# A change to a kernel

A Trainium2 kernel in raw Bass. Each change is traced through the code before it is run; then its result is given, and at the end why.

## The inputs

From the reference program:

~~~python
kernel_name = 'mk_gnn_resnorm_d1_gnn_r64_a62aba'
_drawn_inputs = setup_inputs
def setup_inputs(seed: int=0):
    np.random.seed(seed)
    _w = jnp.asarray
    def _rec_inputs():
        import jax
        import jax.numpy as jnp
        _gk = jax.random.key(seed)
        x = -0.0003713 + 1 * jax.random.normal(jax.random.fold_in(_gk, 1), (100000, 128), jnp.float32)
        src = jax.random.randint(jax.random.fold_in(_gk, 2), (50000,), 0, 100000, jnp.int32)
        dst = jnp.minimum((100000 * jax.random.uniform(jax.random.fold_in(_gk, 3), (50000,)) ** 2.0).astype(jnp.int32), 99999)
        _o = jnp.argsort(dst, stable=True)
        src = src[_o]
        dst = dst[_o]
        edge_attr_64 = 0.000155561 + 1.00019 * jax.random.normal(jax.random.fold_in(_gk, 11), (50000, 64), jnp.float32)
        return (x, src, dst, edge_attr_64)
    x, src, dst, edge_attr_64 = _rec_inputs()
    def _L0_gnn_setup():
        import jax, jax.numpy as jnp
        import numpy as np
        N, E, D, ED = (100000, 9375, 128, 64)
        RMS_EPS = 1.1920929e-07
        DEG_POWER = 0.5
        key = jax.random.key(seed)
        ks = jax.random.split(key, 12)
        s = 0.05
        return {'x': jax.random.normal(ks[0], (N, D), jnp.float32), 'edge_index': jax.random.randint(ks[1], (2, E), 0, N, jnp.int32), 'edge_attr': jax.random.normal(ks[2], (E, ED), jnp.float32), 'W1n': jax.random.normal(ks[3], (D, D), jnp.float32) * s, 'b1n': jnp.zeros((D,), jnp.float32), 'W2n': jax.random.normal(ks[4], (D, D), jnp.float32) * s, 'b2n': jnp.zeros((D,), jnp.float32), 'W1e': jax.random.normal(ks[5], (ED, D), jnp.float32) * s, 'b1e': jnp.zeros((D,), jnp.float32), 'W2e': jax.random.normal(ks[6], (D, D), jnp.float32) * s, 'b2e': jnp.zeros((D,), jnp.float32), 'gin_eps': jnp.float32(0.0), 'rms_w': jnp.ones((D,), jnp.float32)}
    _L0_gnn_all = _L0_gnn_setup()
    _L0_gnn_in = {k: v for k, v in _L0_gnn_all.items() if k in ('W1n', 'b1n', 'W2n', 'b2n', 'W1e', 'b1e', 'W2e', 'b2e', 'gin_eps', 'rms_w')}
    del _L0_gnn_all
    return {'x': x, 'src': src, 'dst': dst, 'edge_attr_64': edge_attr_64, 'L0_gnn_W1n': _L0_gnn_in['W1n'], 'L0_gnn_b1n': _L0_gnn_in['b1n'], 'L0_gnn_W2n': _L0_gnn_in['W2n'], 'L0_gnn_b2n': _L0_gnn_in['b2n'], 'L0_gnn_W1e': _L0_gnn_in['W1e'], 'L0_gnn_b1e': _L0_gnn_in['b1e'], 'L0_gnn_W2e': _L0_gnn_in['W2e'], 'L0_gnn_b2e': _L0_gnn_in['b2e'], 'L0_gnn_gin_eps': _L0_gnn_in['gin_eps'], 'L0_gnn_rms_w': _L0_gnn_in['rms_w']}
def setup_inputs(seed=0):
    import zlib
    import numpy as np
    out = dict(_drawn_inputs(seed))
    spreads = {'L0_gnn_b1n': (0.0, 0.413),
     'L0_gnn_b2n': (0.0, 0.1),
     'L0_gnn_b1e': (0.0, 2.0),
     'L0_gnn_b2e': (0.0, 2.0),
     'L0_gnn_rms_w': (1.0, 0.2)}
    factors = {'edge_attr_64': 6.833, 'L0_gnn_W1e': 6.826, 'L0_gnn_W2e': 5.415}
    for name, (base, spread) in spreads.items():
        noise = np.random.default_rng([zlib.crc32(name.encode()), seed]).standard_normal(out[name].shape)
        drawn = base * np.exp(spread * noise) if base else spread * noise
        out[name] = jnp.asarray(drawn.astype(out[name].dtype))
    for name, factor in factors.items():
        out[name] = (out[name] * factor).astype(out[name].dtype)
    return out
~~~

## The kernel

This version passes the check below. Parts that the changes do not touch are left out, as marked.

~~~python
import concourse.bass as bass
from concourse import mybir
from contextlib import ExitStack
class Count:
    def __init__(self, i, per, base):
        self.i, self.per, self.base = i, per, base
    def __add__(self, k):
        return Count(self.i, self.per, self.base + k)
    def __sub__(self, k):
        return Count(self.i, self.per, self.base - k)
    def __mul__(self, k):
        return Count(self.i, self.per * k, self.base * k)
    def __floordiv__(self, k):
        assert self.per % k == 0
        return Count(self.i, self.per // k, self.base // k)
    def value(self):
        return self.i * self.per + self.base
def build(nc, x, src, dst, edge_attr, W1n, b1n, W2n, b2n, W1e, b1e, W2e, b2e, gin_eps, rms_w, out):
    f32 = mybir.dt.float32
    bf16 = mybir.dt.bfloat16
    f16 = mybir.dt.float16
    i32 = mybir.dt.int32
    ALU = mybir.AluOpType
    ACT = mybir.ActivationFunctionType
    AXIS = mybir.AxisListType
    P = 128
    N, D = x.shape
    E, ED = edge_attr.shape
    RMS_EPS = 1.1920929e-07
    EPS_FLOOR = 1e-12
    LN_EPS = 1e-05
    TB = 4
    W = TB * P
    G, GB = 7, 14
    GT = GB * TB
    BATCHES = G * GB
    T = BATCHES * TB
    PAD = T * P - E
    PAD_P, PAD_K = PAD // GT, PAD % GT
    assert 0 < PAD < GT * P and PAD_K > 0 and PAD_P + 1 <= 16
    NO_NODE = 2 * N
    XS, XF = 40, 8
    SR = 4
    EB, ER = 2, 4
    LB = 4
    DR = 4
    TEMPS = 8
    SKIP = 1000000.0
    BIG = 65536.0
    RB = 4 * TB
    RELOADS = -(-T // RB)
    EARLY = 4
    HIGH = -(-N // P)
    assert HIGH % 2 == 0
    PICK = HIGH // 2
    DIGIT = 2048
    assert E < 65504 and (N + P) * 2 < 2 ** 24
    BN = 16
    ROWS = P * BN
    SPB = BN // TB
    BLOCKS = -(-N // ROWS)
    STEPS = SPB * BLOCKS
    STARTS = [max(N - ROWS * (i + 1), 0) for i in range(BLOCKS)]
    LAST_P = STARTS[-2] // BN
    assert STARTS[-2] % BN == 0 and 96 < LAST_P < P
    XR, AR = 4, 4
    RR, ZR = 4, 16
    OUT_LAG = 6
    OR = 4
    SPLIT = BLOCKS - 4
    LONE, ROUND = 34, SPB * XR
    BOTH = LONE + 3 * ROUND
    SA, SF = BOTH - 7, BOTH - 18
    agg_d = nc.dram_tensor("agg_scratch", (N + P, D), f32)
    agg_rows = agg_d[:, :]
    low_d = nc.dram_tensor("src_low_scratch", (T * P,), f16)
    ends_d = nc.dram_tensor("ends_scratch", (3 * G * P,), f32)
    sums_d = nc.dram_tensor("sums_scratch", (BATCHES * P, TB * D), f32)
    with ExitStack() as ctx:
        def sb(name, shape, dt=f32):
            return ctx.enter_context(nc.sbuf_tensor(name, shape, dt))
        def sem(name):
            return ctx.enter_context(nc.semaphore(name))
        def sems(name, n):
            return [sem(f"{name}{i}") for i in range(n)]
        ident = sb("ident", [P, P])
        iota_i = sb("iota_i", [P, HIGH], i32)
        iota_h = sb("iota_h", [P, HIGH], f16)
        ones_b = sb("ones_b", [P, P], bf16)
        w1e = sb("w1e", [ED, D])
# ... lines 91 to 108 left out
        last_f = sb("last_f", [1, G])
        starts_i = sb("starts_i", [1, BLOCKS], i32)
        starts_f = sb("starts_f", [1, BLOCKS])
        waits_f = sb("waits_f", [1, BLOCKS])
        waits_i = sb("waits_i", [1, BLOCKS], i32)
        counting = ctx.enter_context(ExitStack())
        def sb(name, shape, dt=f32):
            return counting.enter_context(nc.sbuf_tensor(name, shape, dt))
# ... lines 117 to 122 left out
        def sb(name, shape, dt=f32):
            return ctx.enter_context(nc.sbuf_tensor(name, shape, dt))
        reload = sb("reload", [P, 2, RB, D])
        scaled = sb("scaled", [P, SR, TB, D])
        joined = sb("joined", [P, G, D])
        tails = sb("tails", [P, G - 1, D])
        persistent, early = ctx, ctx.enter_context(ExitStack())
        def sb(name, shape, dt=f32):
            return early.enter_context(nc.sbuf_tensor(name, shape, dt))
# ... lines 132 to 169 left out
        def groups(a):
            return a.rearrange("p (r k) -> p r k", r=G)
# ... lines 172 to 174 left out
        def sb(name, shape, dt=f32):
            return digits.enter_context(nc.sbuf_tensor(name, shape, dt))
# ... lines 177 to 182 left out
        def sb(name, shape, dt=f32):
            return setting.enter_context(nc.sbuf_tensor(name, shape, dt))
# ... lines 185 to 187 left out
        def sb(name, shape, dt=f32):
            return early.enter_context(nc.sbuf_tensor(name, shape, dt))
# ... lines 190 to 196 left out
        def sb(name, shape, dt=f32):
            return persistent.enter_context(nc.sbuf_tensor(name, shape, dt))
        on = sb("on", [P, OR, BN, D])
# ... lines 200 to 220 left out
        ps = [ctx.enter_context(nc.psum_tensor(f"bank{i}", [P, 512], f32)) for i in range(8)]
# ... lines 222 to 281 left out
        reloaded = sems("reloaded", 2)
        scattered = sems("scattered", 2)
        tails_in = sem("tails_in")
        fin_summed = sem("fin_summed")
# ... lines 286 to 312 left out
        pool_passed = sem("pool_passed")
        on_main = sem("on_main")
        on_act = sem("on_act")
        on_late = sem("on_late")
        block = ctx.enter_context(nc.Block())
        def at(n):
            return n.value() if isinstance(n, Count) else n
        def need(eng, s, value):
            assert not isinstance(value, Count) or value.base > 0
            if not (isinstance(value, int) and value <= 0):
                eng.wait_ge(s, at(value))
        def run(eng, first, rounds, unroll, step):
            with eng.Fori(0, rounds) as i:
                for u in range(first, first + unroll):
                    step(Count(i, unroll, u), u)
            return first + rounds * unroll
        def apart(eng, passed):
            eng.sem_inc(passed, 1)
        def live(n, total):
            return not isinstance(n, int) or 0 <= n < total
        def column(a, t):
            return a[:, bass.ds(at(t), 1)]
        CONSTS = 9
        ZERO_FIRST, ZERO_MORE, ZERO_THEN = 8, 14, 20
        ZERO_AHEAD = len(agg_zeroed)
        ZERO_BLOCKS = N // ROWS
        ZERO_DMAS = ZERO_BLOCKS + 2
        ZERO_REST = (N + P - ZERO_BLOCKS * ROWS) // BN
        assert (N + P - ZERO_BLOCKS * ROWS) % BN == 0 and 112 < ZERO_REST < P
        SRC_REST, DST_LOADS, WEIGHTS = G - 2 + 3, G - 2 + 6, 8
        COUNTS = (0, 1, 6, 7)
        FIN_LAG = 6
        def of_edge(r, p=0, k=0):
            return (G - 1 - r) * GT * P - PAD + p * GT + k
        def runs_of(edges, at_edge, rows, n):
            return bass.AP(edges.tensor, at_edge, [[GT, rows], [1, n]])
        def stores(s, batches):
            return 16 * len(range(s, batches, SR))
        def scatters(q):
            return sum(t % GT < GT - 1 for k in range(q % 2, q, 2) for t in range(k * RB, min((k + 1) * RB, T)))
        def in_group_order(a, i):
            return a[STARTS[i]:STARTS[i] + ROWS, :].rearrange("(p c) d -> p c d", p=P)
        def late(B):
            return isinstance(B, int) and B >= BLOCKS - 2
        def scaled_steps(n, u, lag, near):
            if not isinstance(n, int) or n < STEPS + 4:
                return [(n - lag, u - lag)] if live(n - lag, STEPS) else []
            def reached(i):
                return min(STEPS + 4 - lag + 2 * (i - STEPS - 4), i - near)
            return [(m, m) for m in range(reached(n), min(reached(n + 1), STEPS))]
        def act_tiles(B):
            return (2, 3) if isinstance(B, int) and (SPLIT <= B < BLOCKS - 2 or B == BLOCKS - 1) else (3,)
        def main_tiles(B):
            return (0, 1) if isinstance(B, int) and B >= SPLIT else (0, 1, 2)
        def late_tiles(B):
            return (2,) if B == BLOCKS - 2 else (0, 1)
        MAIN = STEPS - SPB
        def place(m, u):
            B, w = m // SPB, u // SPB
            return B, w % XR, (w + 1) % AR, u % SPB * TB
        def store_step(eng, k):
            B, o, c = BLOCKS - 1, (BLOCKS - 1) % OR, k * TB
            eng.wait_ge(on_late, SPB + k + 1)
            eng.wait_ge(on_act, B * SPB + k + 1)
            rows = out[0:STARTS[-2], :].rearrange("(p c) d -> p c d", c=BN)
            eng.dma_start(rows[0:96, c:c + TB, :], on[0:96, o, c:c + TB, :]).then_inc(out_sent[o], 16)
            eng.dma_start(rows[96:LAST_P, c:c + TB, :], on[96:LAST_P, o, c:c + TB, :]).then_inc(out_sent[o], 16)
        @block.sync
        def _(sp):
            sp.dma_start(src_x[:, 0:GT], runs_of(src, of_edge(0), P, GT)).then_inc(src_first, 16)
            for r in range(1, G - 1):
                sp.dma_start(src_x[:, r * GT:(r + 1) * GT], runs_of(src, of_edge(r), P, GT)).then_inc(src_rest, 16)
# ... lines 385 to 392 left out
            def zero(first, last):
                for k in range(first, min(last, ZERO_BLOCKS)):
                    need(sp, agg_zeroed[k % ZERO_AHEAD], 16 * (k // ZERO_AHEAD))
                    sp.dma_start(agg_d[k * ROWS:(k + 1) * ROWS, :].rearrange("(p c) d -> p c d", p=P),
                                 zeros[:, :, :]).then_inc(agg_zeroed[k % ZERO_AHEAD], 16)
# ... lines 398 to 416 left out
            def row_loads(q):
                n = min(LB, BATCHES - q * LB) * W
                need(sp, picks_ready, (q - 1) * LB)
                sp.dma_start(lowq[:, q % 2, 0:n],
                             low_d[q * LB * W:q * LB * W + n].rearrange("(o c) -> o c", o=1).partition_broadcast(P)
                             ).then_inc(lowq_in[q % 2], 16)
            def edge_loads(c):
                s, r, k, n = c % ER, c * EB // GB, c * EB * TB % GT, EB * TB * ED
                def rows(lo, hi, skip):
                    sp.dma_start(ea[lo:hi, s, skip:, :].rearrange("p t d -> p (t d)"),
                                 bass.AP(edge_attr.tensor, of_edge(r, lo, k + skip) * ED,
                                         [[GT * ED, hi - lo], [1, n - skip * ED]])).then_inc(ea_in[s], 16)
                need(sp, eaT_done, (c - ER + 1) * EB)
                if r < G - 1:
                    rows(0, P, 0)
                else:
                    assert PAD_K == EB * TB
                    rows(PAD_P + (k == 0), P, 0)
            sp.wait_ge(low_out, 16)
# ... lines 436 to 445 left out
            for c in range(4, BATCHES // EB):
                edge_loads(c)
                if c % 2 == 0 and c // 2 * LB < BATCHES:
                    row_loads(c // 2)
            for s in range(SR):
# ... lines 451 to 453 left out
            def load_x(i):
                need(sp, z_ready, (i - XR + 1) * SPB)
                sp.dma_start(xn[:, i % XR, :, :], in_group_order(x, i)).then_inc(xn_in[i % XR], 16)
            def load_sums(i):
                joins = sp.value_load(waits_i[0:1, i:i + 1], min_val=16, max_val=16 * G)
                need(sp, cT_done, (i - AR + 1) * SPB)
                sp.wait_ge(fin_added, joins)
                sp.dma_start(ag[:, (i + 1) % AR, :, :], in_group_order(agg_d, i)).then_inc(ag_in[(i + 1) % AR], 16)
# ... lines 462 to 469 left out
            sp.wait_ge(msg_ready, BATCHES)
            for i in range(BLOCKS + OUT_LAG):
                if 2 <= i < BLOCKS:
                    load_sums(i)
                if XR <= i < BLOCKS:
                    load_x(i)
                C, o = i - OUT_LAG, (i - OUT_LAG) % OR
                if C == BLOCKS - 1:
                    for k in range(SPB // 2):
                        store_step(sp, k)
                elif C >= 0:
                    sp.wait_ge(on_main, (C + 1) * SPB)
                    sp.wait_ge(on_act, (C + 1) * SPB)
                    if late(C):
                        sp.wait_ge(on_late, SPB)
                    sp.dma_start(in_group_order(out, C), on[:, o, :, :]).then_inc(out_sent[o], 16)
            for o in range(OR):
                blocks = len(range(o, BLOCKS, OR))
                sp.wait_ge(out_sent[o], 16 * (blocks + (2 * SPB - 1) * int((BLOCKS - 1) % OR == o)))
        @block.gpsimd
        def _(pool):
# ... lines 491 to 501 left out
            COUNT_LEAD, MIX_LEAD = 16, 3
            def gather(b):
                if b == XS - TEMPS:
                    pool.wait_ge(lists_ready, 1)
                if b < XS - TEMPS:
                    need(pool, counted, min(BATCHES, b * TB - COUNT_LEAD))
                elif b < XS:
                    need(pool, m_done, b - (XS - TEMPS) - MIX_LEAD)
                else:
                    pool.wait_ge(msg_ready, b - XS + 1)
                if b * TB == GT:
                    pool.wait_ge(src_rest, 16 * SRC_REST)
                need(pool, xs_in[b % XF], b // XF * 16 * TB)
                for j in range(TB):
                    t = b * TB + j
                    pool.indirect_dma_start(out=xs[:, b % XS, j, :], out_offset=None, in_=x,
                                            in_offset=bass.IndirectOffsetOnAxis(ap=src_x[:, t:t + 1], axis=0)
                                            ).then_inc(xs_in[b % XF], 16)
            def refill(q):
                batches = min((q + 1) * RB, T) // TB
                for s in range(SR):
                    pool.wait_ge(stored[s], stores(s, batches))
                need(pool, scattered[q % 2], 16 * scatters(q))
                n = batches - q * RB // TB
                pool.dma_start(reload[:, q % 2, 0:n * TB, :].rearrange("p (b j) d -> p b (j d)", j=TB),
                               bass.AP(sums_d, q * P * RB * D, [[TB * D, P], [P * TB * D, n], [1, TB * D]])
                               ).then_inc(reloaded[q % 2], 16)
            def scatter(t):
                q, c = t // RB, t % RB
                if c == 0:
                    pool.wait_ge(reloaded[q % 2], 16 * (q // 2 + 1))
                if t % GT < GT - 1:
                    pool.indirect_dma_start(out=agg_rows,
                                            out_offset=bass.IndirectOffsetOnAxis(ap=sca_i[:, t:t + 1], axis=0),
                                            in_=reload[:, q % 2, c, :], in_offset=None,
                                            bounds_check=N - 1, oob_is_err=False).then_inc(scattered[q % 2], 16)
                if c == RB // 2 and q + 1 < RELOADS:
                    refill(q + 1)
            def join(r):
                q = ((r + 1) * GT - 1) // RB
                for k in (q, q - 1):
                    n = sum(t % GT < GT - 1 for t in range(k * RB, min((k + 1) * RB, (r + 1) * GT)))
                    pool.wait_ge(scattered[k % 2], 16 * (scatters(k) + n))
                pool.wait_ge(fin_scaled, r + 1)
                need(pool, fin_added, 16 * r)
                pool.indirect_dma_start(out=agg_rows, out_offset=bass.IndirectOffsetOnAxis(ap=fin_i[:, r:r + 1], axis=0),
                                        in_=joined[:, r, :], in_offset=None, bounds_check=N + P - 1,
                                        oob_is_err=True, compute_op=ALU.add).then_inc(fin_added, 16)
            for b in range(4):
                gather(b)
            pool.iota(low_i[:, :], pattern=[[P, 2]], base=0, channel_multiplier=1).then_inc(consts, 1)
            pool.iota(fin_no_i[:, :], pattern=[[1, 1]], base=N, channel_multiplier=1).then_inc(consts, 1)
            pool.iota(starts_i[:, :], pattern=[[-ROWS, BLOCKS]], base=N - ROWS, channel_multiplier=0).then_inc(consts, 1)
            pool.memset(ones_b[:, :], 1.0).then_inc(consts, 1)
            pool.memset(step_m[:, :], 0.0).then_inc(step_set, 1)
            pool.affine_select(out=low_m[:, :], in_=low_m[:, :], compare_op=ALU.is_gt, fill=0.0, base=0,
                               pattern=[[-1, P]], channel_multiplier=1).then_inc(step_set, 1)
            pool.affine_select(out=up_m[:, :], in_=up_m[:, :], compare_op=ALU.is_gt, fill=0.0, base=0,
                               pattern=[[1, P]], channel_multiplier=-1).then_inc(step_set, 1)
            for k, (fill, base) in enumerate(((0.5, 0), (-0.5, 1), (0.5, 1 - P))):
                pool.wait_ge(step_set, 3 + k)
                pool.affine_select(out=step_m[:, :], in_=step_m[:, :], compare_op=ALU.not_equal, fill=fill, base=base,
                                   pattern=[[-1, P]], channel_multiplier=1).then_inc(step_set, 1)
            for b in range(4, XS):
                gather(b)
            BEFORE, BESIDE, EARLY_AT = 10, 150, 300
            for b in range(XS, BATCHES):
                gather(b)
                if b == XS:
                    for k in range(ZERO_AHEAD):
                        pool.wait_ge(agg_zeroed[k], 16 * len(range(k, ZERO_DMAS, ZERO_AHEAD)))
                done, parts = max(b - XS - BEFORE, 0), BATCHES - XS - BEFORE
                if b == XS + BEFORE:
                    refill(0)
                for t in range(done * BESIDE // parts, (done + 1) * BESIDE // parts if b >= XS + BEFORE else 0):
                    scatter(t)
            for t in range(BESIDE, T):
                scatter(t)
                for r in range(G - 1):
                    if t == (EARLY_AT + r if r < EARLY else (r + 1) * GT + 30):
                        join(r)
            join(G - 1)
            def node_step(n, u):
                m, w = n - 6, u - 6
                if live(m, STEPS):
                    _, xsl, _, h = place(m, w)
                    pool.wait_ge(rms_ready, at(m + 1))
                    pool.wait_ge(z_ready, at(m - 1))
                    apart(pool, pool_passed)
                    for j in range(TB):
                        last = pool.tensor_scalar(xsc[:, w % 2, j, :], xn[:, xsl, h + j, :], rms[:, w % 4, j:j + 1], 1.0,
                                                  ALU.mult, ALU.mult)
                    last.then_inc(xsc_ready, 1)
                for m, w in scaled_steps(n, u, 18, 15):
                    if not SF <= w < MAIN:
                        continue
                    v, B, o, h = w % ZR, m // SPB, w // SPB % OR, w % SPB * TB
                    if h == 0:
                        pool.wait_ge(mean_ready, at(B + 1))
                        pool.wait_ge(rstd_ready, at(B + 1))
                        pool.wait_ge(out_sent[o], at(B // OR * 16))
                        apart(pool, pool_passed)
                    for j in main_tiles(B):
                        last = pool.tensor_scalar(on[:, o, h + j, :], z[:, v, j, :],
                                                  neg_mean[:, v // SPB, h + j:h + j + 1],
                                                  rstd[:, v // SPB, h + j:h + j + 1], ALU.add, ALU.mult)
                    last.then_inc(on_main, 1)
            node_step(BOTH - 1, BOTH - 1)
            pool.wait_ge(mean_ready, SF // SPB + 1)
            pool.wait_ge(rstd_ready, SF // SPB + 1)
            pool.wait_ge(on_main, SF)
            for n in range(run(pool, BOTH, 7, ROUND, node_step), STEPS + 15):
                node_step(n, n)
        @block.scalar
        def _(act):
            for r in range(1, G - 1):
                act.dma_start(dst_x[:, r, :], runs_of(dst, of_edge(r) - 1, P, GT + 2)).then_inc(dst_in, 16)
            act.wait_ge(dst_padded, 1)
            for lo, hi, n in ((0, 112, GT + 2), (112, P - 1, GT + 2), (P - 1, P, GT + 1)):
                act.dma_start(dst_x[lo:hi, 0, 0:n], runs_of(dst, of_edge(0, lo) - 1, hi - lo, n)).then_inc(dst_in, 16)
            for lo, hi in ((PAD_P + 1, PAD_P + 113), (PAD_P + 113, P)):
                act.dma_start(dst_x[lo:hi, G - 1, :], runs_of(dst, of_edge(G - 1, lo) - 1, hi - lo, GT + 2)).then_inc(dst_in, 16)
            act.dma_start(dst_x[PAD_P:PAD_P + 1, G - 1, PAD_K + 1:], runs_of(dst, 0, 1, GT - PAD_K + 1)).then_inc(dst_in, 16)
            act.wait_ge(consts, 4)
            act.activation(iota_h[:, :], iota_i[:, :], ACT.Copy).then_inc(iota_set, 1)
            act.wait_ge(dst_in, 16 * DST_LOADS)
            act.activation(dst_f[:, :, :], dst_x[:, :, :], ACT.Copy).then_inc(dst_set, 1)
            act.wait_ge(src_parts, 1)
            act.activation(src_lo[:, :], src_lo_i[:, :], ACT.Copy).then_inc(src_cols, 1)
            act.activation(src_hi[:, :], src_hi_i[:, :], ACT.Copy).then_inc(src_cols, 1)
# ... lines 632 to 637 left out
            def count_step(b, u):
                need(act, counted, b - 1)
                for j in range(TB):
                    act.activation(steps[:, u % 2, j, :], iota_h[:, 0:P], ACT.Sign,
                                   bias=column(dst_step, b * TB + j)).then_inc(steps_ready, 1)
            count_step(0, 0)
            count_step(1, 1)
            run(act, 2, BATCHES // 2 - 1, 2, count_step)
            act.wait_ge(lengths_ready, 2)
            act.activation(dd[:, :], length[:, :], ACT.Sqrt).then_inc(dd_ready, 1)
            act.activation(fin_dd[:, :], fin_len[:, :], ACT.Sqrt).then_inc(dd_ready, 1)
            def take_inputs(b, u):
                act.wait_ge(eaT_done, at(b + 1))
                need(act, h_done, b - 1)
                act.activation(eaT[:, u % 2, :], ps[2][0:ED, :], ACT.Copy).then_inc(eaT_ready, 1)
            def join_scale(r, bank, k):
                act.activation(joined[:, r, :], bank[:, k * D:(k + 1) * D], ACT.Copy, scale=fin_dd[:, r:r + 1]
                               ).then_inc(fin_scaled, 1)
# ... lines 656 to 690 left out
            for b in range(9):
                edge_step(b, b)
            for b in range(run(act, 9, 11, 8, edge_step), BATCHES + 6):
                edge_step(b, b)
                if b == BATCHES:
                    act.wait_ge(fin_summed, EARLY)
                    for r in range(EARLY):
                        join_scale(r, ps[2], r)
                if b == BATCHES + 2:
                    act.wait_ge(fin_summed, G - 1)
                    for r in range(EARLY, G - 1):
                        join_scale(r, ps[3], r - EARLY)
            act.wait_ge(fin_summed, G)
            join_scale(G - 1, ps[7], 0)
            def root_variance(k, c):
                act.wait_ge(variance_ready, at(k + 1))
                need(act, rstd_ready, k - 1)
                act.activation(spread[:, c % 2, :], variance[:, c % 2, :], ACT.Sqrt, bias=ln_eps[:, 0:1],
                               scale=1.0 / D).then_inc(spread_ready, 1)
            def node_step(n, u):
                m, s = n - 6, (u - 6) % 4
                if live(m, STEPS):
                    act.wait_ge(ssq_ready, at(m + 1))
                    need(act, z_ready, m - 3)
                    act.activation(rms[:, s, :], ssq[:, (u - 6) // SPB % 4, s * TB:s * TB + TB], ACT.Sqrt,
                                   bias=rms_eps[:, 0:1], scale=1.0 / D).then_inc(rms_ready, 1)
                m, s = n - 2, (u - 2) % 2
                if live(m, STEPS):
                    act.wait_ge(cT_done, at(m + 1))
                    need(act, hn_done, m - 1)
                    act.activation(cT[:, s, :], ps[s][:, :], ACT.Copy).then_inc(cT_ready, 1)
                m, s = n - 3, (u - 3) % 2
                if live(m, STEPS):
                    act.wait_ge(hn_done, at(m + 1))
                    need(act, o_done, m - 1)
                    act.activation(hn[:, s, :], ps[2 + s][:, :], ACT.Relu, bias=b1n_c[:, 0:1]).then_inc(hn_ready, 1)
                k, c = (n - 16) // SPB, (u - 16) // SPB
                if u % SPB == 0 and live(k, BLOCKS) and not late(k):
                    root_variance(k, c)
                k, c = (n - 14) // SPB, (u - 14) // SPB
                if u % SPB == 2 and late(k) and k < BLOCKS:
                    root_variance(k, c)
                m, w = n - 5, u - 5
                if live(m, STEPS):
                    s = w % 4
                    act.wait_ge(res_ready, at(m + 1))
                    if s == 0:
                        need(act, variance_ready, m // SPB - 3)
                    for j in range(TB):
                        last = act.activation(squares[:, s % 2, j, :], res[:, s, j, :], ACT.Square,
                                              accum_out=ssq[:, w // SPB % 4, s * TB + j:s * TB + j + 1])
                    last.then_inc(ssq_ready, 1)
                for m, w in scaled_steps(n, u, 20, 16):
                    v, B, o, h = w % ZR, m // SPB, w // SPB % OR, w % SPB * TB
                    act.wait_ge(offset_ready, at(B + 1))
                    if h == 0:
                        need(act, out_sent[o], B // OR * 16)
                    for j in act_tiles(B):
                        last = act.activation(on[:, o, h + j, :], z[:, v, j, :], ACT.Identity,
                                              bias=offset[:, v // SPB, h + j:h + j + 1],
                                              scale=rstd[:, v // SPB, h + j:h + j + 1])
                    last.then_inc(on_act, 1)
            for n in range(36):
                node_step(n, n)
            for n in range(run(act, 36, 10, ROUND, node_step), STEPS + 16):
                node_step(n, n)
            for k in range(SPB // 2, SPB):
                store_step(act, k)
        @block.vector
        def _(dve):
            done = [0]
            def link(ins):
                done[0] += 1
                ins.then_inc(dchain, 1)
                dve.wait_ge(dchain, done[0])
            def g3(a):
                return groups(a[:, :])
            dve.memset(dst_x[:, G - 1, :], NO_NODE)
            dve.memset(dst_x[:, 0, GT + 1:GT + 2], NO_NODE).then_inc(dst_padded, 1)
            dve.memset(zeros[:, :, :], 0.0).then_inc(zero_set, 1)
            dve.memset(rms_eps[:, :], RMS_EPS)
            dve.memset(outer[:, :, :], 0.0)
            link(dve.memset(ln_eps[:, :], LN_EPS * RMS_EPS))
# ... lines 774 to 792 left out
            for r in range(G):
                last = dve.tensor_tensor_scan(start[:, r * GT:(r + 1) * GT], fst[:, r * GT:(r + 1) * GT],
                                              fst[:, r * GT:(r + 1) * GT], 0.0, ALU.max, ALU.max)
            link(last)
            dve.tensor_copy(ends[:, 0, :], dst_f[:, :, GT])
            dve.tensor_copy(ends[:, 1, :], groups(start)[:, :, GT - 1])
            dve.tensor_reduce(ends[:, 2, :], groups(left), AXIS.X, ALU.max).then_inc(ends_ready, 1)
            link(dve.scalar_tensor_tensor(groups(sca_f), groups(eqn), SKIP, here, ALU.mult, ALU.add))
            dve.tensor_copy(sca_i[:, :], sca_f)
            dve.wait_ge(iota_set, 1)
            dve.wait_ge(dst_cols, 1)
            def count_step(b, u):
                need(dve, counted, b - 1)
                for j in range(TB):
                    dve.tensor_scalar(oh_hi[:, u % 2, j, :], iota_h[:, :], column(dst_hi, b * TB + j), None,
                                      ALU.is_equal).then_inc(high_hot, 1)
            count_step(0, 0)
            count_step(1, 1)
            run(dve, 2, BATCHES // 2 - 1, 2, count_step)
            dve.wait_ge(consts, CONSTS)
            dve.tensor_copy(low_no[:, :], low_i[:, :])
# ... lines 814 to 829 left out
            def pick_column(u, c):
                return dve.tensor_scalar(picks[:, u % 2, c, :], lowq[:, u // LB % 2, u % LB * W:(u % LB + 1) * W],
                                         low_no[:, c:c + 1], None, ALU.is_equal)
# ... lines 833 to 853 left out
            link(dve.tensor_tensor(masked[:, 2, :, :], rows_b[:, 2, :, :], up3, ALU.mult))
            dve.tensor_reduce(over_g[:, :, :], rows_b[:, 1:3, :, :], AXIS.X, ALU.max)
            link(dve.tensor_reduce(within_g[:, :, :], masked[:, :, :, :], AXIS.X, ALU.max))
            for r in range(G - 2, -1, -1):
                link(dve.tensor_tensor(outer[:, 0, r:r + 1], outer[:, 0, r + 1:r + 2], over_g[:, 0, r + 1:r + 2], ALU.max))
            for r in range(1, G):
                link(dve.tensor_tensor(outer[:, 1, r:r + 1], outer[:, 1, r - 1:r], over_g[:, 1, r - 1:r], ALU.max))
            link(dve.tensor_tensor(outer[:, :, :], outer[:, :, :], within_g[:, 1:3, :], ALU.max))
            link(dve.tensor_tensor(groups(start), groups(start), outer[:, 0, :].unsqueeze(2).to_broadcast([P, G, GT]),
# ... lines 863 to 894 left out
            for g in range(G):
                link(dve.scalar_tensor_tensor(waits_f[:, :], starts_f[:, :], last_f[:, g:g + 1], waits_f[:, :],
                                              ALU.is_le, ALU.add))
            link(dve.tensor_scalar(waits_f[:, :], waits_f[:, :], 1.0, 16.0, ALU.max, ALU.mult))
            dve.tensor_copy(waits_i[:, :], waits_f[:, :]).then_inc(waits_ready, 1)
            dve.wait_ge(src_cols, 2)
            def degree(b, u, j):
                if j == 0:
                    dve.wait_ge(first_counted, at(b + 1))
                    need(dve, ds_ready, b - DR + 1)
                if j == TB // 2:
                    dve.wait_ge(second_counted, at(b + 1))
                return dve.scalar_tensor_tensor(picked[:, j, :], iota_h[:, 0:PICK], column(src_hi, b * TB + j),
                                                ps[COUNTS[j]][:, 0:PICK], ALU.is_equal, ALU.mult,
                                                accum_out=deg[:, u % DR, j:j + 1])
            def floor_degrees(b, u):
                dve.wait_ge(deg_picked, at(b + 1))
                dve.tensor_scalar(deg[:, u % DR, :], deg[:, u % DR, :], 1.0, None, ALU.max).then_inc(deg_floored, 1)
            def invert_degrees(b, u):
                dve.wait_ge(deg_floored, at(b + 1))
                dve.reciprocal(deg[:, u % DR, :], deg[:, u % DR, :]).then_inc(deg_ready, 1)
            def sum_tile(b, u, j):
                if j == 0:
                    dve.wait_ge(weighed, at(b + 1))
                    need(dve, scaled_ready, b - 1)
                need(dve, summed, b * TB + j)
                dve.scalar_tensor_tensor(sums[:, u % 2, j, :], sums[:, (u - (j == 0)) % 2, (j - 1) % TB, :],
                                         column(cont, b * TB + j), weights[:, u % 2, j, :], ALU.mult, ALU.add
                                         ).then_inc(summed, 1)
            def messages(b, u, slot):
                dve.wait_ge(xs_in[u % XF], at((b // XF + 1) * (16 * TB)))
                dve.wait_ge(m_done, at(b + 1))
                need(dve, weighed, b - 1)
                dve.tensor_tensor(msg[:, u % 2, :, :].rearrange("p j d -> p (j d)"), ps[4 + u % 2][:, :],
                                  xs[:, bass.ds(slot, 1), :, :].rearrange("p s j d -> p (s j d)"), ALU.add
                                  ).then_inc(msg_ready, 1)
# ... lines 931 to 970 left out
            def invert_spread(k, c):
                dve.wait_ge(spread_ready, at(k + 1))
                need(dve, on_act, (k - 3) * SPB)
                need(dve, on_main, (k - 3) * SPB)
                dve.reciprocal(rstd[:, c % 4, :], spread[:, c % 2, :]).then_inc(rstd_ready, 1)
            def set_offset(k, c):
                dve.wait_ge(rstd_ready, at(k + 1))
                dve.tensor_tensor(offset[:, c % 4, :], neg_mean[:, c % 4, :], rstd[:, c % 4, :], ALU.mult
                                  ).then_inc(offset_ready, 1)
            def part_means(k, c):
                dve.wait_ge(parts_ready, at(k + 1))
                dve.scalar_tensor_tensor(between[:, c % 2, :], apart2[:, c % 2, :], 32.0, apart2[:, c % 2, :],
                                         ALU.mult, ALU.mult).then_inc(between_ready, 1)
                need(dve, on_main, (k - 3) * SPB)
                dve.tensor_scalar(neg_mean[:, c % 4, :], mean2[:, c % 2, :], -0.5, None, ALU.mult
                                  ).then_inc(mean_ready, 1)
            def sum_parts(k, c):
                dve.wait_ge(between_ready, at(k + 1))
                dve.tensor_tensor(total[:, c % 2, :], between[:, c % 2, :], within[:, c % 2, :], ALU.add
                                  ).then_inc(total_ready, 1)
            def set_variance(k, c):
                dve.wait_ge(total_ready, at(k + 1))
                need(dve, spread_ready, k - 1)
                dve.scalar_tensor_tensor(variance[:, c % 2, :], ssq[:, c % 4, :], LN_EPS, total[:, c % 2, :],
                                         ALU.mult, ALU.add).then_inc(variance_ready, 1)
            def chain(n, u, lag, phase, of_late, operation):
                k = (n - lag) // SPB
                if u % SPB == phase and live(k, BLOCKS) and late(k) == of_late:
                    operation(k, (u - lag) // SPB)
            def finish(m, w, tiles, finished):
                v, B, o, h = w % ZR, m // SPB, w // SPB % OR, w % SPB * TB
                if h == 0:
                    dve.wait_ge(rstd_ready, at(B + 1))
                    dve.wait_ge(mean_ready, at(B + 1))
                    need(dve, out_sent[o], B // OR * 16)
                for j in tiles:
                    last = dve.tensor_scalar(on[:, o, h + j, :], z[:, v, j, :], neg_mean[:, v // SPB, h + j:h + j + 1],
                                             rstd[:, v // SPB, h + j:h + j + 1], ALU.add, ALU.mult)
                last.then_inc(finished, 1)
            def node_step(n, u):
                both = u >= BOTH
                m, s = n - 4, (u - 4) % RR
                if live(m, STEPS):
                    _, xsl, _, h = place(m, u - 4)
                    dve.wait_ge(o_done, at(m + 1))
# ... lines 1016 to 1021 left out
                k, c = (n - 12) // SPB, (u - 12) // SPB % 2
                if u % SPB == 0 and live(k, BLOCKS):
                    dve.wait_ge(stats_ready, at((k + 1) * SPB))
                    dve.tensor_tensor(apart2[:, c, :], stats[:, c, :, 1], stats[:, c, :, 4], ALU.subtract)
# ... lines 1026 to 1028 left out
                m, s = n - 7, (u - 7) % RR
                if live(m, STEPS):
                    dve.wait_ge(res_ready, at(m + 1))
                    if both:
                        dve.wait_ge(z_ready, at(m))
                    q = ps[7][:, :] if both else xsc[:, s % 2, :, :].rearrange("p j d -> p (j d)")
                    dve.tensor_tensor(q, res[:, s, :, :].rearrange("p j d -> p (j d)"), ps[6][:, :],
                                      ALU.mult).then_inc(q_ready, 1)
                m, v = n - 8, (u - 8) % ZR
                if live(m, STEPS):
                    dve.wait_ge(z_ready, at(m + 1))
                    for j in range(TB):
# ... lines 1041 to 1045 left out
                k, c = (n - 17) // SPB, (u - 17) // SPB
                if u % SPB == 1 and live(k, BLOCKS) and not late(k):
                    invert_spread(k, c)
                    if isinstance(k, int) and k == BLOCKS - 3:
                        set_offset(k, c)
                k, c = (n - 18) // SPB, (u - 18) // SPB
                if u % SPB == 2 and live(k, BLOCKS) and not late(k) and not (isinstance(k, int) and k == BLOCKS - 3):
                    set_offset(k, c)
                chain(n, u, 12, 0, True, part_means)
                chain(n, u, 14, 2, True, invert_spread)
                m, w = n - 7, u - 7
                v, s = w % ZR, w % 4
                if live(m, STEPS):
                    _, xsl, _, h = place(m, w)
                    dve.wait_ge(q_ready, at(m + 1))
                    need(dve, on_act, m - ZR + 1)
                    if both:
                        need(dve, on_main, m - ZR + 1)
                        dve.wait_ge(xsc_ready, at(m - SA + 1))
                        dve.tensor_tensor(z[:, v, :, :].rearrange("p j d -> p (j d)"), ps[7][:, :],
                                          xsc[:, w % 2, :, :].rearrange("p j d -> p (j d)"), ALU.add).then_inc(z_ready, 1)
                    else:
                        dve.wait_ge(rms_ready, at(m + 1))
                        for j in range(TB):
                            last = dve.scalar_tensor_tensor(z[:, v, j, :], xn[:, xsl, h + j, :], rms[:, s, j:j + 1],
                                                            xsc[:, w % 2, j, :], ALU.mult, ALU.add)
                        last.then_inc(z_ready, 1)
                chain(n, u, 12, 0, True, sum_parts)
                if live(n - 18, STEPS) and not both:
                    finish(n - 18, u - 18, (0, 1, 2), on_main)
                m = n - 16
                if isinstance(n, int) and (BLOCKS - 2) * SPB <= m < STEPS:
                    finish(m, m, late_tiles(m // SPB), on_late)
            for n in range(LONE):
                node_step(n, n)
            run(dve, LONE, (BOTH - LONE) // ROUND, ROUND, node_step)
            for n in range(run(dve, BOTH, 7, ROUND, node_step), STEPS + 16):
                node_step(n, n)
        @block.tensor
        def _(pe):
            pe.wait_ge(ident_s, 1)
            pe.wait_ge(src_cols, 1)
            for j in range(TB):
                last = pe.transpose(ps[2][0:BATCHES, j * P:(j + 1) * P],
                                    src_lo[:, :].rearrange("p (b j) -> p j b", j=TB)[:, j, :], ident[:, :])
            last.then_inc(low_turned, 1)
            pe.wait_ge(ends_ready, 1)
            pe.transpose(ps[3][0:3 * G, 0:P], ends[:, :, :].rearrange("p q r -> p (q r)"), ident[:, :]).then_inc(ends_turned, 1)
            def count_step(b, u):
                s = u % 2
                for j in range(TB):
                    pe.wait_ge(high_hot, at(b * TB + j + 1))
                    pe.wait_ge(steps_ready, at(b * TB + j + 1))
                    first = isinstance(b, int) and b == 0 and j == 0
                    end = isinstance(b, int) and b == BATCHES - 1 and j == TB - 1
                    pe.matmul(ps[0][:, :], steps[:, s, j, :], oh_hi[:, s, j, 0:512], start=first, stop=end)
                    last = pe.matmul(ps[1][:, 0:HIGH - 512], steps[:, s, j, :], oh_hi[:, s, j, 512:HIGH],
                                     start=first, stop=end)
                last.then_inc(counted, 1)
            for b in range(2):
                count_step(b, b)
            for b in range(run(pe, 2, BATCHES // 2 - 2, 2, count_step), BATCHES):
                count_step(b, b)
            pe.wait_ge(step_set, 6)
# ... lines 1110 to 1115 left out
            def pick_counts(b, u, half):
                pe.wait_ge(picks_ready, at(b + 1))
                need(pe, deg_picked if half else first_picked, b)
                for j in range(TB // 2):
                    tile = half * TB // 2 + j
                    for c in range(2):
                        for d in range(2):
                            last = pe.matmul(ps[COUNTS[tile]][:, 0:PICK], picks[:, u % 2, c, tile * P:(tile + 1) * P],
                                             table[:, c, d, :], start=c == 0 and d == 0, stop=c == 1 and d == 1)
                last.then_inc(second_counted if half else first_counted, 1)
            def turn_inputs(b, u):
                c = u // EB
                pe.wait_ge(ea_in[c % ER], at((b // (EB * ER) + 1) * 16))
                apart(pe, pe_passed)
                for j in range(TB):
                    last = pe.transpose(ps[2][0:ED, j * P:(j + 1) * P], ea[:, c % ER, u % EB * TB + j, :], ident[:, :])
                last.then_inc(eaT_done, 1)
            def join_tails(r, bank, k, of):
                pe.matmul(bank[:, k * D:(k + 1) * D], same[:, r, :], of, start=True, stop=True).then_inc(fin_summed, 1)
# ... lines 1135 to 1158 left out
            for b in range(8):
                edge_step(b, b)
            for b in range(run(pe, 8, 11, 8, edge_step), BATCHES + 1):
                edge_step(b, b)
                if b == BATCHES - 1:
                    pe.wait_ge(tails_in, 16)
                    for r in range(EARLY):
                        join_tails(r, ps[2], r, tails[:, r, :])
            for r in range(EARLY, G - 1):
                join_tails(r, ps[3], r - EARLY, tails[:, r, :])
            pe.wait_ge(summed, T)
            join_tails(G - 1, ps[7], 0, sums[:, (BATCHES - 1) % 2, TB - 1, :])
            def node_step(n, u):
                m, s = n - 4, (u - 4) % 2
                if live(m, STEPS):
                    need(pe, res_ready, m - 1)
                    pe.matmul(ps[4 + s][:, :], ones_b[:, :], bias[:, 1, :, :].rearrange("p j d -> p (j d)"),
                              start=True, stop=False)
                    pe.wait_ge(hn_ready, at(m + 1))
                    for j in range(TB):
                        last = pe.matmul(ps[4 + s][:, j * P:(j + 1) * P], hn[:, s, j * P:(j + 1) * P], w2n[:, :],
                                         start=False, stop=j == TB - 1)
                    last.then_inc(o_done, 1)
                m, s = n - 1, (u - 1) % 2
                if live(m, STEPS):
                    B, xsl, asl, h = place(m, u - 1)
                    pe.wait_ge(xn_in[xsl], at((B // XR + 1) * 16))
                    need(pe, cT_ready, m - 1)
                    for j in range(TB):
                        pe.matmul(ps[s][:, j * P:(j + 1) * P], xn[:, xsl, h + j, :], ident[:, :], is_transpose=True,
                                  start=j == 0, stop=False)
                    pe.wait_ge(ag_in[asl], at((B // AR + 1) * 16))
                    for j in range(TB):
                        last = pe.matmul(ps[s][:, j * P:(j + 1) * P], ag[:, asl, h + j, :], ident[:, :],
                                         is_transpose=True, start=False, stop=j == TB - 1)
                    last.then_inc(cT_done, 1)
                m, s = n - 2, (u - 2) % 2
                if live(m, STEPS):
                    if isinstance(m, int) and m < 2:
                        pe.wait_ge(fin_scaled, G)
                    pe.wait_ge(cT_ready, at(m + 1))
                    need(pe, hn_ready, m - 1)
                    pe.matmul(ps[2 + s][:, :], w1n[:, :], cT[:, s, :], start=True, stop=True).then_inc(hn_done, 1)
# ... lines 1202 to 1205 left out
_INS = ['x', 'src', 'dst', 'edge_attr_64', 'L0_gnn_W1n', 'L0_gnn_b1n', 'L0_gnn_W2n', 'L0_gnn_b2n', 'L0_gnn_W1e',
        'L0_gnn_b1e', 'L0_gnn_W2e', 'L0_gnn_b2e', 'L0_gnn_gin_eps', 'L0_gnn_rms_w']
def kernel(**inputs):
# ... lines 1209 to 1214 left out
    for name in _INS:
# ... lines 1216 to 1218 left out
        args.append(nc.dram_tensor(f"in_{name}", a.shape, _mybir.dt.from_np(a.dtype), kind="ExternalInput").ap())
    out = nc.dram_tensor("out_0", arrays["in_x"].shape, _mybir.dt.float32, kind="ExternalOutput").ap()
# ... lines 1221 to 1224 left out
~~~

## The check

Each version is built for the chip and then run in the instruction-level simulator with its race detector on. The run must end, and the outputs must be finite and agree with the reference within bounds. A version can fail by a data race, a semaphore race, a deadlock, NaN or inf, wrong values, a read of memory that it has not written, or a refusal by the build. The simulator fills memory that was never written with NaN and refuses most reads of bytes that still belong to an earlier tile. The race detector takes semaphore waits and drains, with what follows from them, as order. Queue order serves between TensorE's matmuls and transposes, except in the row-tile case below; on another engine it does not order a compute instruction's write after an earlier compute instruction's read, whatever the distance. It also counts as data races, when nothing orders them, two engines on one PSUM bank and 32-partition quadrant, reads included; two matmuls from different row tiles of one tiling mode into one bank and quadrant; and two Pool instructions in which different Q7 cores both read or both write the same 16 partitions, the cores being counted from each operand's start partition. A wait on an engine's compute instruction covers its earlier compute instructions. Most reads of SBUF or PSUM bytes last written under another tensor's name are refused, padding included.

## Change 1, to the kernel above

~~~diff
--- before.py
+++ after.py
@@ -69,7 +69,7 @@
     OR = 4
     SPLIT = BLOCKS - 4
     LONE, ROUND = 34, SPB * XR
-    BOTH = LONE + 3 * ROUND
+    BOTH = LONE + 4 * ROUND
     SA, SF = BOTH - 7, BOTH - 18
     agg_d = nc.dram_tensor("agg_scratch", (N + P, D), f32)
     agg_rows = agg_d[:, :]
@@ -360,10 +360,12 @@
             def reached(i):
                 return min(STEPS + 4 - lag + 2 * (i - STEPS - 4), i - near)
             return [(m, m) for m in range(reached(n), min(reached(n + 1), STEPS))]
-        def act_tiles(B):
-            return (2, 3) if isinstance(B, int) and (SPLIT <= B < BLOCKS - 2 or B == BLOCKS - 1) else (3,)
-        def main_tiles(B):
-            return (0, 1) if isinstance(B, int) and B >= SPLIT else (0, 1, 2)
+        def act_tiles(m, w):
+            B = m // SPB
+            return (2, 3) if w < SF or isinstance(B, int) and (SPLIT <= B < BLOCKS - 2 or B == BLOCKS - 1) else (3,)
+        def main_tiles(m, w):
+            B = m // SPB
+            return (0, 1) if w < SF or isinstance(B, int) and B >= SPLIT else (0, 1, 2)
         def late_tiles(B):
             return (2,) if B == BLOCKS - 2 else (0, 1)
         MAIN = STEPS - SPB
@@ -537,11 +539,11 @@
                                             bounds_check=N - 1, oob_is_err=False).then_inc(scattered[q % 2], 16)
                 if c == RB // 2 and q + 1 < RELOADS:
                     refill(q + 1)
+            def last_block(r):
+                return ((r + 1) * GT - 1) // RB
             def join(r):
-                q = ((r + 1) * GT - 1) // RB
-                for k in (q, q - 1):
-                    n = sum(t % GT < GT - 1 for t in range(k * RB, min((k + 1) * RB, (r + 1) * GT)))
-                    pool.wait_ge(scattered[k % 2], 16 * (scatters(k) + n))
+                for k in (last_block(r), last_block(r) - 1):
+                    pool.wait_ge(scattered[k % 2], 16 * scatters(k + 2))
                 pool.wait_ge(fin_scaled, r + 1)
                 need(pool, fin_added, 16 * r)
                 pool.indirect_dma_start(out=agg_rows, out_offset=bass.IndirectOffsetOnAxis(ap=fin_i[:, r:r + 1], axis=0),
@@ -564,7 +566,7 @@
                                    pattern=[[-1, P]], channel_multiplier=1).then_inc(step_set, 1)
             for b in range(4, XS):
                 gather(b)
-            BEFORE, BESIDE, EARLY_AT = 10, 150, 300
+            BEFORE, BESIDE = 10, 135
             for b in range(XS, BATCHES):
                 gather(b)
                 if b == XS:
@@ -578,7 +580,7 @@
             for t in range(BESIDE, T):
                 scatter(t)
                 for r in range(G - 1):
-                    if t == (EARLY_AT + r if r < EARLY else (r + 1) * GT + 30):
+                    if t == max(BESIDE + 12 + r, (last_block(r) + 1) * RB + 3):
                         join(r)
             join(G - 1)
             def node_step(n, u):
@@ -601,7 +603,7 @@
                         pool.wait_ge(rstd_ready, at(B + 1))
                         pool.wait_ge(out_sent[o], at(B // OR * 16))
                         apart(pool, pool_passed)
-                    for j in main_tiles(B):
+                    for j in main_tiles(m, w):
                         last = pool.tensor_scalar(on[:, o, h + j, :], z[:, v, j, :],
                                                   neg_mean[:, v // SPB, h + j:h + j + 1],
                                                   rstd[:, v // SPB, h + j:h + j + 1], ALU.add, ALU.mult)
@@ -610,7 +612,7 @@
             pool.wait_ge(mean_ready, SF // SPB + 1)
             pool.wait_ge(rstd_ready, SF // SPB + 1)
             pool.wait_ge(on_main, SF)
-            for n in range(run(pool, BOTH, 7, ROUND, node_step), STEPS + 15):
+            for n in range(run(pool, BOTH, 6, ROUND, node_step), STEPS + 15):
                 node_step(n, n)
         @block.scalar
         def _(act):
@@ -745,14 +747,16 @@
                     act.wait_ge(offset_ready, at(B + 1))
                     if h == 0:
                         need(act, out_sent[o], B // OR * 16)
-                    for j in act_tiles(B):
+                    for j in act_tiles(m, w):
                         last = act.activation(on[:, o, h + j, :], z[:, v, j, :], ACT.Identity,
                                               bias=offset[:, v // SPB, h + j:h + j + 1],
                                               scale=rstd[:, v // SPB, h + j:h + j + 1])
                     last.then_inc(on_act, 1)
             for n in range(36):
                 node_step(n, n)
-            for n in range(run(act, 36, 10, ROUND, node_step), STEPS + 16):
+            run(act, 36, 4, ROUND, node_step)
+            assert 36 + 4 * ROUND == SF + 20
+            for n in range(run(act, SF + 20, 6, ROUND, node_step), STEPS + 16):
                 node_step(n, n)
             for k in range(SPB // 2, SPB):
                 store_step(act, k)
@@ -1072,14 +1076,14 @@
                         last.then_inc(z_ready, 1)
                 chain(n, u, 12, 0, True, sum_parts)
                 if live(n - 18, STEPS) and not both:
-                    finish(n - 18, u - 18, (0, 1, 2), on_main)
+                    finish(n - 18, u - 18, main_tiles(n - 18, u - 18), on_main)
                 m = n - 16
                 if isinstance(n, int) and (BLOCKS - 2) * SPB <= m < STEPS:
                     finish(m, m, late_tiles(m // SPB), on_late)
             for n in range(LONE):
                 node_step(n, n)
             run(dve, LONE, (BOTH - LONE) // ROUND, ROUND, node_step)
-            for n in range(run(dve, BOTH, 7, ROUND, node_step), STEPS + 16):
+            for n in range(run(dve, BOTH, 6, ROUND, node_step), STEPS + 16):
                 node_step(n, n)
         @block.tensor
         def _(pe):
~~~

### Trace

1. Hunks in order.
 - `BOTH` gets 4 rounds instead of 3, which also moves `SA` and `SF`.
 - `act_tiles` and `main_tiles` take (m, w) and use `w < SF`. They choose who writes tile 2 of `on`.
 - `join(r)` waits on `scattered[...]` for whole reload blocks and gets the helper `last_block`.
 - `BESIDE` goes from 150 to 135, and `EARLY_AT` is dropped.
 - `join(r)` is issued at a new t.
 - Pool passes (m, w), and its loop runs 6 rounds.
 - ACT passes (m, w), and its loop is split in two with an assert.
 - DVE `finish` uses `main_tiles`, and its last loop runs 6 rounds.

2. Constants. T = 392, GT = 56, BATCHES = 98, RB = 16, RELOADS = 25, BLOCKS = 49, STEPS = 196, SPB = 4, ROUND = 16. `BOTH` goes 82 → 98, `SA` 75 → 91 and `SF` 64 → 80. Every shift is 16, one full period of ZR = 16, XR·SPB = 16 and OR·SPB = 16, so each static slot taken from u keeps its value.

3. Loop coverage.
 - Pool: 98 + 6·16 = 194, as before (82 + 7·16).
 - DVE: 34 + 4·16 = 98, then 98 + 96 = 194.
 - ACT: 36 + 64 = 100, and `SF + 20` = 100, so the assert holds. Then 100 + 96 = 196, as before.
 No step is lost or doubled.

4. Tile split, for a w that is only the base of a Count.
 - ACT n < 36: w = n-20 ≤ 15, so (2, 3).
 - ACT first loop: w is 16..31 and m reaches 31+48 = 79, all below 80, so (2, 3) is right for every trip.
 - ACT second loop: w is 80..95, m starts at 80 and B is a Count, so (3,).
 - DVE: n-18 runs 0..79, with w at most 31, so (0, 1). After that `both` stops `finish`.
 - Pool: w starts at 80, so (0, 1, 2) while B is a Count.
 In the integer tails w ≥ 80, so the old rules on `SPLIT` and `BLOCKS - 2` decide. Each of the four tiles is written once.

5. Does tile 2 of `on` reach the output in order? SP waits `on_main` and `on_act`, both at (C+1)·SPB, before its DMA. Slot reuse by ACT has `need(act, out_sent[o], B // OR * 16)` at h == 0. At the switch B = 20, slot 0, Pool waits `out_sent[0]` ≥ 80. That is blocks 0, 4, 8, 12 and 16 sent, the last of them only after ACT wrote tile 2. Ordered.

6. Does DVE overwrite z tile 2 while ACT reads it? DVE does `need(dve, on_act, m - ZR + 1)` before the z write. For m = 16 that is `on_act` ≥ 1, so ACT's tile 2 of step 0 has been read. DVE's own reads in `finish` of m-16 come at n = m+2 and the write at n = m+7. The `q_ready` wait on a later DVE instruction lies between them and covers the reads. With `both`, `on_main` is waited as well. ACT's scalars `offset` and `rstd` are guarded by `offset_ready` before the read and by `on_act` ≥ (k-3)·SPB in `invert_spread` before `rstd` is rewritten; `set_offset` then waits `rstd_ready`.

7. The handover to Pool. `node_step(97, 97)` on Pool makes m = 91 = `SA`, slot 1 of `xsc`. DVE last used that slot for m = 89, and Pool's `z_ready` ≥ 90 covers it. DVE at n = 98 wants `xsc_ready` ≥ 91-91+1 = 1, which is met. Pool then waits `mean_ready` 21, `rstd_ready` 21 and `on_main` 80. DVE does `invert_spread` of k = 20 at n = 4·20+17 = 97 and finishes m = 79 at n = 97, both before it needs more from Pool. No cycle forms. Pool's first `on_main` increment follows the full 80, so the two incrementing engines never mix.

8. The scatter schedule. parts = 98-40-10 = 48. At b = 97, done is 47 and the range ends at 48·135//48 = 135, where `range(BESIDE, T)` begins. Each t is issued once. `refill` now asks for `stored` no earlier than before, so no new early wait arises.

9. When is each join issued? `last_block` is 3, 6, 10, 13, 17, 20 for r = 0..5. The second term is 67, 115, 179, 227, 291, 339 and the first is 147+r. So t = 147, 148, 179, 227, 291, 339. All are at least 135 and below 392, and they ascend, so `need(pool, fin_added, 16 * r)` never waits for a later join.

10. What does `16 * scatters(k + 2)` count? `range(k % 2, k + 2, 2)` takes block k and all earlier ones of its parity. At r = 2, k = 10: block 10 ended at t = 175, so all its scatters were issued by 179. For k = 9 the wait is `scattered[1]` ≥ 16·scatters(11). For r = 6, k = 24 and `min((k + 1) * RB, T)` stops at 392. All values are reachable.

11. Could block 11's DMAs, in flight on `scattered[1]` at t = 179, fill the count meant for block 9? The Trainium skill's DMA page warns of exactly that for DMAs sharing a semaphore. But `refill(11)`, called at t = 168, already did `need(pool, scattered[1], 16 * scatters(11))` before any block 11 scatter. The same holds at t = 147: `refill(9)` and `refill(8)` waited for everything before blocks 9 and 8, and blocks 3 and 6 lie below. For parity k, block k+2 is not yet issued at r = 2..5. So the counts are exact.

12. An accumulating DMA beside a scatter is dangerous on shared bytes. At t = 147 scatters of group 2 are in flight. Edges are sorted, and `of_edge` gives larger r the lower nodes. `sca_f` skips a row whose next edge has the same node, so group r+1 scatters only nodes that end there. `join(r)` targets nodes ending in group r or a higher-node group. Those are disjoint rows. The kernel before had the same overlap at r = 4, t = 310 (scatters 304..309 of group 5), and the new waits cover a superset of group r.

13. Can a join at 147 deadlock? It waits `fin_scaled` ≥ 1 from ACT at b == BATCHES, after `fin_summed` 4 from PE. All gathers have been issued by then. The printed edge phase waits for gathers, not for scatters. `edge_step` and the `tails_in` load are partly left out. The printed waits show no need for later Pool work.

14. Node loads now pass `fin_added` sooner. `waits_i` counts the groups whose last node reaches the block's start, so later scatters touch lower rows only. The zeroing was waited for at b == XS. The first two `load_sums` are in left-out lines.

15. Forecast: it should pass. The riskiest new access is `join(r)` accumulating at t = 147 beside live scatters. It is closed by the `need(pool, scattered[q % 2], ...)` inside `refill` together with disjoint rows. Next is ACT reading z tile 2, closed by `need(dve, on_act, m - ZR + 1)`. What remains is the left-out early loads.

Verdict before the run: it passes the check (chance of passing: 87 in 100).

### Result

The version passed the check. It also gave the right result on a Trainium2 chip.

## Why change 1 passed

A near version failed with a semaphore race:

~~~text
SemaphoreRace: Pool (I-3161) waits for semaphore $177 scattered0 >= 1376, which can be met by Pool (I-3119) (incremented it to 1280), Pool (I-3122) (incremented it to 1296), Pool (I-3125) (incremented it to 1312), Pool (I-3128) (incremented it to 1328), Pool (I-3131) (incremented it to 1344), Pool (I-3134) (incremented it to 1360), Pool (I-3137) (incremented it to 1376) and also by Pool (I-3134) (incremented it to 1360), Pool (I-3137) (incremented it to 1376), Pool (I-3140) (incremented it to 1392), Pool (I-3149) (incremented it to 1408), Pool (I-3152) (incremented it to 1424), Pool (I-3155) (incremented it to 1440), Pool (I-3158) (incremented it to 1456): on hardware the wait may pass after [cut]
~~~

From that version to this one:

~~~diff
--- before.py
+++ after.py
@@ -540,9 +540,9 @@
                 if c == RB // 2 and q + 1 < RELOADS:
                     refill(q + 1)
+            def last_block(r):
+                return ((r + 1) * GT - 1) // RB
             def join(r):
-                q = ((r + 1) * GT - 1) // RB
-                for k in (q, q - 1):
-                    n = sum(t % GT < GT - 1 for t in range(k * RB, min((k + 1) * RB, (r + 1) * GT)))
-                    pool.wait_ge(scattered[k % 2], 16 * (scatters(k) + n))
+                for k in (last_block(r), last_block(r) - 1):
+                    pool.wait_ge(scattered[k % 2], 16 * scatters(k + 2))
                 pool.wait_ge(fin_scaled, r + 1)
                 need(pool, fin_added, 16 * r)
@@ -581,5 +581,5 @@
                 scatter(t)
                 for r in range(G - 1):
-                    if t == max(BESIDE + 12 + r, (r + 1) * GT + 4):
+                    if t == max(BESIDE + 12 + r, (last_block(r) + 1) * RB + 3):
                         join(r)
             join(G - 1)
~~~

The easiest place to break is `join(r)`, which waits on `scattered0` or `scattered1` while later scatters raise the same semaphore. The near version waited for a partial block: for r = 2, block 10 gave 16·(79 + 7) = 1376, the scatters t = 160..166. But it joined at max(149, 172) = 172, after t = 168..172 of the same block had been issued. The message lists two sets of seven increments that can meet the wait: 1280 to 1376, and 1360 to 1456, whose last five, from 1392, are t = 168..172. The DMA page of the Trainium skill states the rule: DMAs sharing a semaphore can fill each other's count before the earlier one has fully landed. The message reports the same ambiguity.

Now `16 * scatters(k + 2)` asks for whole blocks, 16·94 = 1504 for block 10. The join comes at `(last_block(r) + 1) * RB + 3` = 179, past block 10's end at 175 and before block 12 starts at 192. The other parity's count was already met in `refill(11)` at t = 168.

The kernel before used partial counts too, but joined r = 2 at t = 302. `refill(18)`, at t = 280, had already waited for all even blocks below 18. For r = 4 at t = 310, `refill(19)` at t = 296 had done the same for block 17.

The trace in hindsight. The forecast was right. Step 11 decided it: it asked whether later DMAs on `scattered[1]` could fill the count, and closed that with `need(pool, scattered[q % 2], 16 * scatters(q))` in `refill`; steps 9 and 10 supplied the join times and counts, which recount correctly.

Step 12 is false in "scatters 304..309 of group 5": at t = 310 in the kernel before, `scatter(310)` came before `join(4)`, so 304..310 could be in flight.

Step 12's disjoint rows, step 13's `edge_step` and `tails_in`, and step 14's early loads rested on left-out lines. The pass and the right chip result settle these doubts for the tested inputs.

To carry over. When a wait on a semaphore shared by many DMAs is moved earlier, list every increment that is not ordered after the wait. Unless the target has already been covered for the waiting engine, as by the `refill` waits in the kernel before, the target must be their full total, or each increment beyond it must be ordered after those that it counts, as by an earlier wait before the later DMAs were issued.
